# A change to a kernel

A Trainium2 kernel in raw Bass. Each change is traced through the code before it is run; then its result is given, and at the end why.

## The inputs

From the reference program:

~~~python
kernel_name = 'mk_adj_preln_d2_adj_r2_5ba231'
_drawn_inputs = setup_inputs
def setup_inputs(seed: int=0):
    np.random.seed(seed)
    _w = jnp.asarray
    def _rec_inputs():
        import jax
        import jax.numpy as jnp
        _gk = jax.random.key(seed)
        x = -0.0002928 + 1 * jax.random.normal(jax.random.fold_in(_gk, 1), (8, 1024, 256), jnp.float32)
        _a = jax.random.bernoulli(jax.random.fold_in(_gk, 2), 0.00195312, (1024, 1024))
        _a = jnp.logical_or(_a, jnp.swapaxes(_a, -1, -2))
        _a = jnp.logical_or(_a, jnp.eye(1024, dtype=bool))
        adj = _a.astype(jnp.int32)
        return (x, adj)
    x, adj = _rec_inputs()
    def _L0_gnn_setup():
        import jax, jax.numpy as jnp
        import numpy as np
        D_MODEL = 256
        NUM_HEADS = 8
        D_HEAD = D_MODEL // NUM_HEADS
        B, N = (4, 1024)
        key = jax.random.key(seed)
        ks = jax.random.split(key, 10)
        s = 1.0 / np.sqrt(D_MODEL)
        inp = {'h': jax.random.normal(ks[0], (B, N, D_MODEL), dtype=jnp.float32), 'adj': jax.random.randint(ks[1], (N, N), 0, 2, dtype=jnp.int32), 'Wq': jax.random.uniform(ks[2], (D_MODEL, D_MODEL), jnp.float32, -s, s), 'bq': jax.random.uniform(ks[3], (D_MODEL,), jnp.float32, -s, s), 'Wk': jax.random.uniform(ks[4], (D_MODEL, D_MODEL), jnp.float32, -s, s), 'bk': jax.random.uniform(ks[5], (D_MODEL,), jnp.float32, -s, s), 'Wv': jax.random.uniform(ks[6], (D_MODEL, D_MODEL), jnp.float32, -s, s), 'bv': jax.random.uniform(ks[7], (D_MODEL,), jnp.float32, -s, s), 'Wo': jax.random.uniform(ks[8], (D_MODEL, D_MODEL), jnp.float32, -s, s), 'bo': jax.random.uniform(ks[9], (D_MODEL,), jnp.float32, -s, s)}
        return inp
    _L0_gnn_all = _L0_gnn_setup()
    _L0_gnn_in = {k: v for k, v in _L0_gnn_all.items() if k in ('Wq', 'bq', 'Wk', 'bk', 'Wv', 'bv', 'Wo', 'bo')}
    del _L0_gnn_all
    def _L1_gnn_setup():
        import jax, jax.numpy as jnp
        import numpy as np
        B, K, DIN, DOUT = (32, 64, 256, 256)
        key = jax.random.key(seed)
        k1, k2, k3, k4 = jax.random.split(key, 4)
        x = jax.random.normal(k1, (B, K, DIN), dtype=jnp.float32)
        adj = jax.random.randint(k2, (K, K), 0, 2, dtype=jnp.int32)
        W = jax.random.normal(k3, (DOUT, 2 * DIN), dtype=jnp.float32) * 0.02
        b = jax.random.normal(k4, (DOUT,), dtype=jnp.float32) * 0.02
        return {'x': x, 'adj': adj, 'W': W, 'b': b}
    _L1_gnn_all = _L1_gnn_setup()
    _L1_gnn_in = {k: v for k, v in _L1_gnn_all.items() if k in ('W', 'b')}
    del _L1_gnn_all
    return {'x': x, 'adj': adj, 'L0_gnn_Wq': _L0_gnn_in['Wq'], 'L0_gnn_bq': _L0_gnn_in['bq'], 'L0_gnn_Wk': _L0_gnn_in['Wk'], 'L0_gnn_bk': _L0_gnn_in['bk'], 'L0_gnn_Wv': _L0_gnn_in['Wv'], 'L0_gnn_bv': _L0_gnn_in['bv'], 'L0_gnn_Wo': _L0_gnn_in['Wo'], 'L0_gnn_bo': _L0_gnn_in['bo'], 'L1_gnn_W': _L1_gnn_in['W'], 'L1_gnn_b': _L1_gnn_in['b']}
def setup_inputs(seed=0):
    import zlib
    import numpy as np
    out = dict(_drawn_inputs(seed))
    spreads = {}
    factors = {'L0_gnn_Wq': 5.952,
     'L0_gnn_bq': 8.0,
     'L0_gnn_Wk': 5.825,
     'L0_gnn_bk': 8.0,
     'L0_gnn_bv': 2.727}
    for name, (base, spread) in spreads.items():
        noise = np.random.default_rng([zlib.crc32(name.encode()), seed]).standard_normal(out[name].shape)
        drawn = base * np.exp(spread * noise) if base else spread * noise
        out[name] = jnp.asarray(drawn.astype(out[name].dtype))
    for name, factor in factors.items():
        out[name] = (out[name] * factor).astype(out[name].dtype)
    return out
~~~

## The kernel

This version passes the check below. Parts that the changes do not touch are left out, as marked.

~~~python
from contextlib import ExitStack
import concourse.bass as bass
from concourse import mybir
F32 = mybir.dt.float32
F16 = mybir.dt.float16
F8 = mybir.dt.float8e4
BF16 = mybir.dt.bfloat16
I32 = mybir.dt.int32
ALU = mybir.AluOpType
ACT = mybir.ActivationFunctionType
B, N, D = 8, 1024, 256
HEADS, DH = 8, 32
P = 128
NT = N // P
KC = D // P
GH = P // DH
QB = 4
QK_DMAS = 2 * 4
UNITS = HEADS * NT
BLOCKS = UNITS // 8
W_SCALE = 64.0
SCALE = float(DH) ** -0.5
EPS = 1e-5
NEG = -1e30
WQ, WK, WV, WO, WI = 0, D, 2 * D, 3 * D, 4 * D
W_COLS = 6 * D
TERMS = [(0, 0), (0, 1), (1, 0)]
def unit(u):
    return u // 32, u // 8 % QB, u // 2 % GH, u % 2
def block_of(k):
    return k % BLOCKS // QB, k % QB
FRONT = ((22, 25, 27, 29), (30, 33, 35, 37), (36, 39, 41, 43), (42, 45, 47, 49))
TAIL = ((50, 57, 59, 61), (1, 8, 9, 11), (3, 11, 13, 17), (10, 17, 19, 21))
SUMS = (23, 28, 31, 36, 51, 53, 55, 57)
PV = (10, 10, 12, 12, 14, 14, 16, 16)
KT = 6
FRONT_ALONE = (8, 9, 18), (10, 11, 19), (12, 13, 20), (14, 15, 21)
SECOND = 1, 3, 5, 7
LOAD_SECOND_LATE = 12, 13, 14, 15, 16, 17, 18, 19
TAIL_ALONE = (None, (1, 8, 9, 10), (2, 11, 12, 13), (5, 14, 15, 16))
SUMS_ALONE = tuple(range(17, 25))
PV_ALONE = (10, 10, 10, 10, 11, 11, 11, 11)
ADJ = (11, 12, 13, 14, 16, 17, 18, 19)
ADJ_LOADS = (0, 9, 11, 13, 13, 14, 15, 15)
WEIGHTS_HI = 5, 11
WEIGHTS_LO = 8, 13
BIASES = 22
LOAD_SECOND = (4, 6, 8, 10, 13, 15, 17, 19)
LOAD_FIRST = (40, 41, 42, 43, 44, 45, 46, 47), (52, 53, 54, 55, 56, 57, 58, 59)
LOAD_V = 1, 21
LOAD_V_LATE = 6, 21
class Plan:
    def __init__(self, prev, own, front, front_steps=FRONT, tail_steps=TAIL, sums=SUMS, last_pv=PV, steps=UNITS, flip=0,
                 kinds="qkv", second=()):
        self.prev, self.own, self.front = prev, own, front
# ... lines 56 to 75 left out
    def turn_step(self, job):
        return self.front_steps[job[1]][0] if job[0] == "front" else self.tail_steps[job[1]][1]
    def turns_at(self, s):
        done = [self.turn_step(j) - 2 if j[0] == "front" else self.tail_steps[j[1]][0] + 1 for j in self.norms]
        return [i for i, at in enumerate(done) if at == s]
    def fill(self, kind, index):
        return [p[1:] for p in self.pieces].index((kind, index)) + 1
    def last_reader(self, job):
        return self.fill("v", job[1]) if job[0] == "front" else self.fill("m", 2 * job[1] + 1)
    def messages(self, tile):
        return [p[2] for p in self.pieces if p[1] == "m"].index(tile) + 1
    def projected(self, kind, index):
        return self.projections.index((kind, index))
    def piece_at(self, s, kind, offset=0):
        return [p[2] for p in self.pieces if p[0] == s - offset and p[1] == kind]
    def norms_at(self, s, offset):
        return [(i, j) for i, j in enumerate(self.norms) if self.turn_step(j) == s - offset]
    def exists(self, i):
        return self.prev if i < 0 else self.own
    def unit_at(self, s, offset=0):
        return [u for u in (s - offset,) if self.exists(u) and u < UNITS]
    def sums_at(self, s):
        return [k for k in range(-1, BLOCKS) if self.exists(k) and 8 * k + 9 == s]
    def pv_at(self, s, offset=0):
        found = []
        for k in range(-2, BLOCKS):
            tiles = [t for t in range(NT) if 8 * k + (self.last_pv if k == -1 else PV)[t] == s - offset]
            if self.exists(k) and tiles:
                found.append((k, tiles))
        return found
    def blocks_at(self, s, offset):
        return [k for k, tiles in self.pv_at(s, offset) if tiles[-1] == NT - 1]
# ... lines 108 to 131 left out
    def __init__(self, plan, sems, earlier=None):
        self.plan, self.sems = plan, sems
        self.before = earlier.plan if earlier else None
        self.next = None
        if earlier:
            earlier.next = self
        self.base = dict.fromkeys(sems, 0)
        if earlier:
            for name in sems:
                self.base[name] = earlier.base[name] + self.before.totals().get(name, 0)
    def known(self, name, n):
        return n > 0 or self.before is not None and name in self.before.totals()
    def count(self, name, n):
        return self.sems[name], self.base[name] + n
def buffer_before(u):
    u_of_batch = u % UNITS
    if u_of_batch == UNITS - 1:
        return u - UNITS
    return u - 3 if u_of_batch >= 3 else u - 4
def gnn_kernel(nc, x, adj, w_t, b_qk, b_v, b_o, b_msg, ident, qk_dram, v_dram, out):
    qk_other = nc.dram_tensor("qk_other", (2, 2, KC, P, N), F16, kind="Internal").ap()
    v16_dram = nc.dram_tensor("v16_next", (2, (NT - KT) * P, D), F16, kind="Internal").ap()
    with ExitStack() as ctx:
        def sb(name, shape, dt):
            return ctx.enter_context(nc.sbuf_tensor(name, shape, dt))
        def pb(name, shape, dt):
            return ctx.enter_context(nc.psum_tensor(name, shape, dt))
# ... lines 159 to 168 left out
        deg_scaled = sb("deg_scaled", [P, NT], F32)
# ... lines 170 to 194 left out
        m32 = sb("m32", [P, 2, 2 * D], F32)
        base = sb("base", [P, NT, D], F32)
# ... lines 197 to 207 left out
        side_ps = pb("side_ps", [P, 512], F32)
        sems = {}
        def sem(name):
            sems[name] = ctx.enter_context(nc.semaphore(name))
            return sems[name]
# ... lines 213 to 220 left out
        s_degscaled = sem("s_degscaled")
# ... lines 222 to 284 left out
        sems = {name: sem(f"s_{name}") for name in round_sems}
        def x1_of(m):
            return base[:, 2 * m:2 * m + 2, :]
        def rows_of_qk(eng, batch, g, done, which, rows, nodes=slice(0, N)):
            part, to = ((rows // 2, q_op), (rows % 2, k_op))[which]
            eng.dma_start(to[DH * rows:DH * rows + DH, GH * g:GH * g + GH, nodes],
                          qk_of[batch % 2][which, part, g].rearrange("(h p) n -> p h n", p=DH)[:, :, nodes]
                          ).then_inc(done, 16)
        def h_lo(eng, r, order):
            eng.wait_ge(*r.count("hhi", order + 1))
            eng.tensor_tensor(h16[:, 1, :, :], h32[:, :, :], h16[:, 0, :, :],
                              ALU.subtract).then_inc(r.sems["hlo"], 1)
        def halves_of(kind, n):
            return qk16[:, "qk".index(kind) if kind in "qk" else n % 2, :, :, :]
        def qk_lo(eng, r, kind, n):
            halves = halves_of(kind, n)
            eng.wait_ge(*r.count("qkhi", r.plan.projected(kind, n) + 1))
            eng.tensor_tensor(halves[:, 1, :, :], qk32[:, :, :], halves[:, 0, :, :],
                              ALU.subtract).then_inc(r.sems["qklo"], 1)
        def o_lo(eng, r, k):
            g, qb = block_of(k)
            at = slice(2 * P * qb, 2 * P * qb + 2 * P)
            eng.wait_ge(*r.count("ohi", k + 1))
            eng.tensor_tensor(o16[:, 1, g, at], o32[:, :], o16[:, 0, g, at],
                              ALU.subtract).then_inc(r.sems["olo"], 1)
        def copied(plan, kind, index):
            return m32[:, plan.copies.index((kind, index)) % 2, :]
        def message_lo(eng, r, tile):
            copy = m32[:, r.plan.copies.index(("m", tile)) % 2, :]
            eng.wait_ge(*r.count("msghi", r.plan.messages(tile)))
            eng.tensor_tensor(msg16[:, tile, 1, :], copy[:, D:2 * D], msg16[:, tile, 0, :],
                              ALU.subtract).then_inc(r.sems["msglo"], 1)
        def add_own_bias(eng, r, order, tile):
            i = r.plan.messages(tile)
            eng.wait_ge(*r.count("ownbias", i))
            eng.wait_ge(*r.count("relu", order + 1))
            eng.tensor_tensor(base[:, tile, :], base[:, tile, :], own_bias[:, :], ALU.add).then_inc(r.sems["self"], 1)
        def own_terms(eng, r, tile):
            i = r.plan.messages(tile)
            eng.wait_ge(*r.count("m32", i))
            eng.wait_ge(*r.count("self", i))
            eng.tensor_tensor(base[:, tile, :], base[:, tile, :], copied(r.plan, "m", tile)[:, 0:D],
                              ALU.add).then_inc(r.sems["base"], 1)
        def probs_of(u):
            if u % UNITS == UNITS - 1:
                return msg16[:, NT // 2:NT, :, :].rearrange("p t a c -> p (t a c)").bitcast(F32)
            return probs[:, u % UNITS % 3, :]
        def turned_of(r, job):
            if r is SETUP:
                return base[:, 2 * job[1]:2 * job[1] + 2, :].rearrange("p t c -> p (t c)").bitcast(F16).rearrange(
                    "p (a t c n) -> p a t c n", a=2, t=2, c=KC)
            return h_t[:, (r.plan.norms.index(job) + r.plan.flip) % 2, :, :, :, :]
        x_late = msg16[:, NT // 2:NT, :, :].rearrange("p t a c -> p (t a c)").bitcast(F32).rearrange(
            "p (n t c) -> p n t c", n=2, t=2)
        def normed(r, order, job):
            if job[0] == "tail":
                return x1_of(job[1])[:, :, :]
            if r is SETUP and order >= 2:
                return x_late[:, order - 2, :, :]
            return x_in[:, (order + r.plan.flip) % 2, :, :]
        def side_bank(plan, kind, index):
            return side_ps if plan.own or plan.fill(kind, index) % 2 == 0 else s_ps[:, 1, 512:1024]
        x_t = x.rearrange("b (t p) c -> b p t c", p=P)
# ... lines 348 to 354 left out
        SETUP = Round(front_only, sems)
        ROUNDS = [Round(Plan(prev=False, own=True, front=True, second=SECOND), sems, SETUP)]
# ... lines 357 to 361 left out
        REST = Round(Plan(prev=True, own=False, front=False, tail_steps=TAIL_ALONE, sums=SUMS_ALONE,
# ... lines 363 to 365 left out
        def _(sp):
            def load_x(r, i, b):
                kind, n = r.plan.norms[i]
                plan, place = (r.plan, i - 2) if i >= 2 else (r.before, i - 2)
                if plan:
# ... lines 371 to 373 left out
                    else:
                        done = plan.tails.index(m) + 1 - (0 if i >= 2 else len(plan.tails))
                        sp.wait_ge(*r.count("x1done", done))
                batch = b + 1 if kind == "front" else (b if n == 0 else b - 1)
                sp.dma_start(x_in[:, (i + r.plan.flip) % 2, :, :],
                             x_t[bass.ds(batch, 1), :, 2 * n:2 * n + 2, :].rearrange("b p t c -> p (b t) c")
                             ).then_inc(r.sems[("x0", "x1")[(i + r.plan.flip) % 2]], 16)
            def turn_h(r, order):
# ... lines 382 to 385 left out
                elif order >= 2:
                    sp.wait_ge(*r.count("side", r.plan.last_reader(r.plan.norms[order - 2])))
                elif r.before is not SETUP:
                    read = r.before.last_reader(r.before.norms[order - 2])
                    sp.wait_ge(*r.count("side", read - len(r.before.pieces)))
                sp.dma_start_transpose(turned_of(r, r.plan.norms[order]).rearrange("p a t c n -> p (a t c) n"),
                                       h16[:, :, :, :].rearrange("p a t c -> p (a t c)")
                                       ).then_inc(r.sems["ht"], 16)
            def keep_qk(r, n, which, b):
                if n == 0 and r.known("qk1", 0):
                    sp.wait_ge(*r.count("qk1", 0))
                sp.wait_ge(*r.count("qklo", r.plan.projected("qk"[which], n) + 1))
                sp.dma_start(qk_of[(b + 1) % 2][which].rearrange("a g p n -> p (a g) n")[:, :, 2 * P * n:2 * P * n + 2 * P],
                             qk16[:, which, :, :, :].rearrange("p a g n -> p (a g) n")
                             ).then_inc(r.sems[("qkept", "kkept")[which]], 16)
            def keep_group(r, kind, n):
                sp.wait_ge(*r.count("qklo", r.plan.projected(kind, n) + 1))
                for which in range(2):
                    sp.dma_start(qk_of[0][which, :, "fs".index(kind)].rearrange("a p n -> p a n")[:, :, 2 * P * n:2 * P * n + 2 * P],
                                 halves_of(kind, n)[:, :, which, :]).then_inc(r.sems[("qkept", "kkept")[n % 2]], 16)
# ... lines 406 to 418 left out
            def load_qk(batch, g, done, which, rows, nodes=slice(0, N)):
                rows_of_qk(sp, batch, g, done, which, rows, nodes)
            def load_v(r, g):
                sp.wait_ge(*r.count("vkept", 0))
                if r.known("pv", 0):
                    sp.wait_ge(*r.count("pv", (-QB, 0)[g]))
                sp.dma_start(v_op[:, g, :, :], v_rows[:, 0:KT, P * g:P * g + P]).then_inc(r.sems[("vop0", "vop1")[g]], 16)
                sp.dma_start(v_op16[:, g, :, :, :].rearrange("p a t c -> p (a t) c"),
                             v16_rows.rearrange("p a t c -> p (a t) c")[:, :, P * g:P * g + P]
                             ).then_inc(r.sems[("vhop0", "vhop1")[g]], 16)
            def turn_probs(r, u):
                _, _, hh, qt = unit(u % UNITS)
                k = u // 8
                sp.wait_ge(*r.count("plo", u + 1))
                if u % 8 == 0 and r.known("pv", k - 1):
                    sp.wait_ge(*r.count("pv", k - 1))
                sp.dma_start_transpose(
                    probs_t16[:, k % 2, hh, :, :, P * qt:P * qt + P].rearrange("p a t q -> p (a t) q"),
                    probs16[:, u % 4, :, :].rearrange("p a n -> p (a n)")
                ).then_inc(r.sems[f"pt{u % 4}"], 16)
            def store(r, i, b):
                sp.wait_ge(*r.count("result", 2 * i + 2))
                sp.dma_start(out_t[bass.ds(b - 1, 1), :, 2 * i:2 * i + 2, :].rearrange("b p t c -> p (b t) c"),
                             base[:, 2 * i:2 * i + 2, :]).then_inc(r.sems[("stored0", "stored1", "stored", "stored")[i]], 16)
            def load_weights(i):
                at = (slice(0, WV), slice(WV, W_COLS))[i]
                sp.dma_start(w_raw[:, :, at], w_t.rearrange("(c p) n -> p c n", p=P)[:, :, at]).then_inc(s_wload[i], 16)
            def load_adj(t):
                sp.dma_start(adj_raw[:, t, :], adj[P * t:P * t + P, :]).then_inc(s_adjload[t], 16)
            def load_biases():
                sp.dma_start(bias_v, b_v.rearrange("o (c p) -> p (o c)", p=P),
                             allow_slow_non_contiguous=True).then_inc(s_const, 16)
                for to, of in ((bias_o, b_o), (bias_msg, b_msg)):
                    sp.dma_start(to[:, :], of.to_broadcast([P, D])).then_inc(s_const, 16)
            def a_round(r, b):
                for s in range(r.plan.steps):
                    for u in r.plan.unit_at(s, 2):
                        turn_probs(r, u)
                    load_second = LOAD_SECOND_LATE if r.plan.second else LOAD_SECOND
                    if r.plan.own and s in load_second:
                        i = load_second.index(s)
                        if i == 0 and r.plan.second:
                            sp.wait_ge(*r.count("qkept", 64))
                            sp.wait_ge(*r.count("kkept", 64))
                        elif i == 0:
                            sp.wait_ge(*r.count("scores", 0))
                        load_qk(b, 1, r.sems["qk1"], 1 - i // 4, i % 4)
                    for half in range(2):
                        if r.plan.own and r.plan.front and s in LOAD_FIRST[half]:
                            i = LOAD_FIRST[half].index(s)
                            if i == 0:
                                sp.wait_ge(*r.count("qkept", 16 * r.plan.second + 32 * half + 32))
                                sp.wait_ge(*r.count("kkept", 16 * r.plan.second + 32 * half + 32))
                                sp.wait_ge(*r.count("scores", UNITS // 2))
                            load_qk(b + 1, 0, r.sems["qk0"], 1 - i // 4, i % 4, slice(N // 2 * half, N // 2 * half + N // 2))
                    for g in range(KC):
                        if r.plan.own and s == (LOAD_V_LATE if r.plan.second else LOAD_V)[g]:
                            load_v(r, g)
                    for i in r.plan.turns_at(s):
                        if r is SETUP and i < 2:
                            continue
                        if i + 2 < len(r.plan.norms):
                            load_x(r, i + 2, b)
                        elif r.next:
                            load_x(r.next, i + 2 - len(r.plan.norms), b + 1)
                    for order, _ in r.plan.norms_at(s, -1):
                        turn_h(r, order)
                        if r is SETUP and order == 0:
                            load_weights(1)
                    if r is SETUP:
                        for t in range(1, NT):
                            if ADJ_LOADS[t] == s:
                                load_adj(t)
                        if s == ADJ_LOADS[NT - 1]:
                            load_biases()
                    for kind in "fs":
                        for n in r.plan.piece_at(s, kind, 2):
                            keep_group(r, kind, n)
                    for n in r.plan.piece_at(s, "q", 2):
                        keep_qk(r, n, 0, b)
                    for n in r.plan.piece_at(s, "k", 2):
                        keep_qk(r, n, 1, b)
                    for n in r.plan.piece_at(s, "v", 2):
                        keep_v(r, n)
                    if r is SETUP and s == FRONT_ALONE[3][1] + 3:
                        sp.wait_ge(*r.count("qkept", 64))
                        sp.wait_ge(*r.count("kkept", 64))
                        for rows in range(4):
                            load_qk(0, 0, r.sems["qk0"], 0, rows)
                    for i in r.plan.piece_at(s, "a", 2):
                        if i % 2:
                            store(r, i // 2, b)
# ... lines 511 to 522 left out
        def _(pe):
            def adj_transposes(t):
                pe.wait_ge(s_adj16, t + 1)
                if t >= 2:
                    pe.wait_ge(s_adjt, t - 1)
                bank = t_ps[:, t % 2, :].bitcast(F16)
                for j in range(NT):
                    mm = pe.transpose(bank[:, P * j:P * j + P], adj16[:, t % 2, P * j:P * j + P], ident16)
                mm.then_inc(s_adjtp, 1)
# ... lines 532 to 547 left out
            def transposes(r, u):
                pe.wait_ge(*r.count("exp", u + 1))
                for half in range(2):
                    if r.known("copy0", u):
                        pe.wait_ge(*r.count(("copy0", "copy1")[half], u))
                    for j in range(min(4, KT - 4 * half)):
                        k = 4 * half + j
                        mm = pe.transpose(t_ps[:, half, P * j:P * j + P], probs_of(u)[:, P * k:P * k + P],
                                          ident32[:, :])
                    mm.then_inc(r.sems["tp"], 1)
# ... lines 558 to 581 left out
                            mm = pe.matmul(o_ps[at, 0:2 * P], v_op16[:, g, v_part, t - KT, at],
                                           probs_t16[:, k % 2, hh, p_part, t - KT, :],
                                           start=False, stop=(t == NT - 1 and i == 2))
                if tiles[-1] == NT - 1:
                    mm.then_inc(r.sems["pv"], 1)
            def turn_inverse(r, k):
                pe.wait_ge(*r.count("inv", k + 1))
                for qt in range(2):
                    mm = pe.transpose(o_ps[:, 2 * P + P * qt:2 * P + P * qt + P],
                                      inv_sum[:, qt, :, :].rearrange("p h d -> p (h d)"), ident32[:, :])
                mm.then_inc(r.sems["invtp"], 1)
            def bank_read(r, kind, index):
                at = r.plan.fill(kind, index) - (1 if r.plan.own else 2)
                if at < 0:
                    return
                if at == 0:
                    if r.before:
                        pe.wait_ge(*r.count("m32" if r.before.own else "v32", 0))
                    return
                _, before, i = r.plan.pieces[at - 1]
                if before in "qkfs":
                    pe.wait_ge(*r.count("qk32", r.plan.projected(before, i) + 1))
                elif before == "v":
                    pe.wait_ge(*r.count("v32", i + 1))
                elif before == "o":
                    pe.wait_ge(*r.count("x1done", r.plan.tails.index(i) + 1))
                elif before == "m":
                    pe.wait_ge(*r.count("m32", r.plan.messages(i)))
                else:
                    pe.wait_ge(*r.count("sum32", i + 1))
            def q_or_k(r, n, which):
                bank = side_bank(r.plan, "qk"[which], n)
                turned = turned_of(r, ("front", n))
                if which == 0:
                    pe.wait_ge(*r.count("ht", 16 * (r.plan.norms.index(("front", n)) + 1)))
                bank_read(r, "qk"[which], n)
                for g in range(KC):
                    col = (WQ, WK)[which] + P * g
                    for i, (w_part, h_part) in enumerate(TERMS):
                        for c in range(KC):
                            mm = pe.matmul(bank[:, 2 * P * g:2 * P * g + 2 * P], w16[:, w_part, c, col:col + P],
                                           turned[:, h_part, :, c, :], start=(i + c == 0), stop=(i == 2 and c == KC - 1))
                mm.then_inc(r.sems["side"], 1)
            def group_of_q_and_k(r, kind, n):
                bank = side_bank(r.plan, kind, n)
                turned = turned_of(SETUP, ("front", n))
                if kind == "f":
# ... lines 629 to 632 left out
                for which in range(2):
                    col = (WQ, WK)[which] + P * "fs".index(kind)
                    for i, (w_part, h_part) in enumerate(TERMS):
                        for c in range(KC):
                            mm = pe.matmul(bank[:, 2 * P * which:2 * P * which + 2 * P], w16[:, w_part, c, col:col + P],
                                           turned[:, h_part, :, c, :], start=(i + c == 0), stop=(i == 2 and c == KC - 1))
                mm.then_inc(r.sems["side"], 1)
            def v_pair(r, n):
                bank = side_bank(r.plan, "v", n)
# ... lines 642 to 646 left out
                for t in range(2):
                    for i, (h_part, w_part) in enumerate(TERMS):
                        for c in range(KC):
                            mm = pe.matmul(bank[:, D * t:D * t + D], turned[:, h_part, t, c, :],
                                           w16[:, w_part, c, WV:WV + D], start=(i + c == 0),
                                           stop=(i == 2 and c == KC - 1))
                mm.then_inc(r.sems["side"], 1)
            def output_product(r, m):
                bank = side_bank(r.plan, "o", m)
                done = QB + m + 1 - (BLOCKS if m else 0)
                pe.wait_ge(*r.count("ohi", done))
                pe.wait_ge(*r.count("olo", done))
                bank_read(r, "o", m)
                for t in range(2):
                    at = (2 * m + t) * P
                    for i, (o_part, w_part) in enumerate(TERMS):
                        for c in range(KC):
                            mm = pe.matmul(bank[:, D * t:D * t + D], o16[:, o_part, c, at:at + P],
                                           w16[:, w_part, c, WO:WO + D], start=(i + c == 0),
                                           stop=(i == 2 and c == KC - 1))
                mm.then_inc(r.sems["side"], 1)
            def messages(r, tile):
                bank = side_bank(r.plan, "m", tile)
                turned = turned_of(r, ("tail", tile // 2))
                if tile % 2 == 0:
                    pe.wait_ge(*r.count("ht", 16 * (r.plan.norms.index(("tail", tile // 2)) + 1)))
                bank_read(r, "m", tile)
                for i, (h_part, w_part) in enumerate(TERMS):
                    for c in range(KC):
                        mm = pe.matmul(bank[:, :], turned[:, h_part, tile % 2, c, :], w16[:, w_part, c, WI:WI + 2 * D],
                                       start=(i + c == 0), stop=(i == 2 and c == KC - 1))
                mm.then_inc(r.sems["side"], 1)
            def bias_of_v():
                pe.wait_ge(s_biasvhi, 1)
                pe.wait_ge(s_biasvlo, 1)
                for i, (v_part, w_part) in enumerate(TERMS):
                    for c in range(KC):
                        mm = pe.matmul(o_ps[:, 0:D], o16[:, v_part, c, 0:P], w16[:, w_part, c, WO:WO + D],
                                       start=(i + c == 0), stop=(i == 2 and c == KC - 1))
                mm.then_inc(s_biasps, 1)
            def neighbour_sums(r, i):
                bank = side_bank(r.plan, "a", i)
                bank_read(r, "a", i)
                for j in range(NT):
                    if i == 0 and j >= NT // 2:
                        pe.wait_ge(*r.count("msghi", r.plan.messages(j)))
                        pe.wait_ge(*r.count("msglo", r.plan.messages(j)))
                    for part in range(2):
                        mm = pe.matmul(bank[:, 0:D], adj_t[:, j, P * i:P * i + P], msg16[:, j, part, :],
                                       start=(j + part == 0), stop=(j == NT - 1 and part == 1))
                mm.then_inc(r.sems["side"], 1)
# ... lines 698 to 713 left out
            def a_round(r):
                for s in range(r.plan.steps):
                    if r.plan.own:
                        scores(r, s)
                    for u in r.plan.unit_at(s, 2):
                        transposes(r, u)
                    for k, tiles in r.plan.pv_at(s):
                        times_v(r, k, tiles)
                    for k in r.plan.blocks_at(s, 0):
                        turn_inverse(r, k)
                    side(r, s)
                    if r is SETUP and s - 1 in ADJ:
                        adj_transposes(ADJ.index(s - 1))
                    if r is SETUP and s == BIASES:
                        bias_of_v()
# ... lines 729 to 734 left out
        def _(act):
            def adj_float(t):
                act.wait_ge(s_adjload[t], 16)
                if t >= 2:
                    act.wait_ge(s_adjtp, t - 1)
                nc.scalar.activation(adj16[:, t % 2, :], adj_raw[:, t, :], ACT.Copy,
                                     accum_out=deg[:, t:t + 1]).then_inc(s_adj16, 1)
            def weight_hi(i):
                at = (slice(0, WV), slice(WV, W_COLS))[i]
                act.wait_ge(s_wload[i], 16)
                nc.scalar.activation(w16[:, 0, :, at], w_raw[:, :, at], ACT.Copy, scale=W_SCALE).then_inc(s_whi, 1)
            def exponentials(r, u):
                act.wait_ge(*r.count("masked", u + 1))
                at = probs_of(u)
                nc.scalar.activation(at, at, ACT.Exp, bias=neg_max[:, u:u + 1], scale=-1.0,
                                     accum_out=row_sum[:, u:u + 1]).then_inc(r.sems["exp"], 1)
            def copy_half(r, u):
                _, _, hh, qt = unit(u % UNITS)
                act.wait_ge(*r.count("tp", 2 * u + 1))
                if r is ROUNDS[0] and u == 0:
                    act.wait_ge(s_mask, NT)
                nc.scalar.copy(probs_t[:, u // 8 % 2, hh, 0:4, P * qt:P * qt + P],
                               t_ps[:, 0, :].rearrange("p (k q) -> p k q", k=4)).then_inc(r.sems["copy0"], 1)
            def copy_inverse(r, k):
                act.wait_ge(*r.count("invtp", k + 1))
                if r.known("ohi", k):
                    act.wait_ge(*r.count("ohi", k))
                    act.wait_ge(*r.count("olo", k))
                nc.scalar.copy(o32[:, :], o_ps[:, 2 * P:4 * P]).then_inc(r.sems["invt"], 1)
# ... lines 764 to 775 left out
            def copy_qk(r, n, which):
                bank = side_bank(r.plan, "qk"[which], n)
                act.wait_ge(*r.count("side", r.plan.fill("qk"[which], n)))
                done = r.plan.projected("qk"[which], n)
                act.wait_ge(*r.count("qkhi", done))
                act.wait_ge(*r.count("qklo", done))
                for g in range(KC):
                    op = nc.scalar.activation(qk32[:, g, :], bank[:, 2 * P * g:2 * P * g + 2 * P],
                                              ACT.Identity, bias=bias_qk[:, which, g:g + 1],
                                              scale=(SCALE if which == 0 else 1.0) / W_SCALE)
                op.then_inc(r.sems["qk32"], 1)
            def copy_group(r, kind, n):
                bank = side_bank(r.plan, kind, n)
                g = "fs".index(kind)
                act.wait_ge(*r.count("side", r.plan.fill(kind, n)))
                done = r.plan.projected(kind, n)
                if r.known("qkhi", done):
                    act.wait_ge(*r.count("qkhi", done))
                    act.wait_ge(*r.count("qklo", done))
                else:
                    act.wait_ge(s_biases, 1)
# ... lines 797 to 801 left out
            def copy_v(r, n):
                bank = side_bank(r.plan, "v", n)
                act.wait_ge(*r.count("side", r.plan.fill("v", n)))
                copy_buffer_free(r, r.plan.copies.index(("v", n)))
                if 2 * n >= KT:
                    act.wait_ge(*r.count("qkept", 64 + 16 * r.plan.second))
                    nc.scalar.activation(v16[:, 0, :, :].rearrange("p t c -> p (t c)"), bank[:, :], ACT.Copy,
                                         scale=1.0 / W_SCALE).then_inc(r.sems["vhi"], 1)
                nc.scalar.activation(copied(r.plan, "v", n), bank[:, :], ACT.Copy,
                                     scale=1.0 / W_SCALE).then_inc(r.sems["v32"], 1)
            def copy_buffer_free(r, use):
                plan = r.plan if use >= 2 else r.before
                at = r.plan.pieces[r.plan.fill(*r.plan.copies[use]) - 1][0]
                if not plan:
                    return
                kind, i = plan.copies[use - 2]
                if kind == "m":
                    done = plan.messages(i) - (0 if use >= 2 else 2 * len(plan.tails))
                    act.wait_ge(*r.count("base", done))
                    act.wait_ge(*r.count("msglo", done))
                elif kind == "v":
                    if 2 * i < KT:
                        act.wait_ge(*r.count("vkept", 16 * (i + 1) - (0 if use >= 2 else 64)))
                    else:
                        act.wait_ge(*r.count("vlo", 1 - (0 if use >= 2 else 1)))
                else:
                    act.wait_ge(*r.count("result", i + 1 - (0 if use >= 2 else NT)))
            def copy_messages(r, tile):
                bank = side_bank(r.plan, "m", tile)
                use = r.plan.copies.index(("m", tile))
                act.wait_ge(*r.count("side", r.plan.fill("m", tile)))
                copy_buffer_free(r, use)
                if r is ROUNDS[0] and tile == 0:
                    act.wait_ge(s_degscaled, 1)
                nc.scalar.activation(m32[:, use % 2, 0:D], bank[:, 0:D], ACT.Copy, scale=deg_scaled[:, tile:tile + 1])
                nc.scalar.copy(m32[:, use % 2, D:2 * D], bank[:, D:2 * D]).then_inc(r.sems["m32"], 1)
            def spread_own_bias(r, tile):
                i = r.plan.messages(tile)
                if i > 1:
                    act.wait_ge(*r.count("self", i - 1))
                elif r.known("self", 0):
                    act.wait_ge(*r.count("self", 0))
                nc.scalar.activation(own_bias[:, :], bias_msg[:, :], ACT.Copy, scale=deg[:, tile:tile + 1]
                                     ).then_inc(r.sems["ownbias"], 1)
            def copy_sums(r, i):
                bank = side_bank(r.plan, "a", i)
                use = r.plan.copies.index(("a", i))
                act.wait_ge(*r.count("side", r.plan.fill("a", i)))
                copy_buffer_free(r, use)
                nc.scalar.activation(m32[:, use % 2, 0:D], bank[:, 0:D], ACT.Copy,
                                     scale=1.0 / W_SCALE).then_inc(r.sems["sum32"], 1)
            def side(r, s):
                for kind in "fs":
                    for n in r.plan.piece_at(s, kind):
# ... lines 856 to 873 left out
            def a_round(r):
                for s in range(r.plan.steps):
                    for u in r.plan.unit_at(s, 2):
                        copy_half(r, u)
                    for k in r.plan.blocks_at(s, 1):
                        copy_inverse(r, k)
                    if r.plan.own:
                        exponentials(r, s)
                    if r is SETUP and s in WEIGHTS_HI:
                        weight_hi(WEIGHTS_HI.index(s))
                    side(r, s)
                    if r is SETUP and s in ADJ:
                        adj_float(ADJ.index(s))
                    if r is SETUP and s == FRONT_ALONE[3][1] + 4:
                        act.wait_ge(*r.count("qkept", 64))
                        act.wait_ge(*r.count("kkept", 64))
                        for rows in range(4):
                            rows_of_qk(act, 0, 0, r.sems["qk0"], 1, rows)
# ... lines 892 to 896 left out
        def _(dve):
            def adj_turned(t):
                dve.wait_ge(s_adjtp, t + 1)
                nc.vector.tensor_copy(adj_t[:, :, P * t:P * t + P],
                                      t_ps[:, t % 2, :].bitcast(F16).rearrange("p (j q) -> p j q", j=NT),
                                      saturate=False).then_inc(s_adjt, 1)
            def weight_lo(i):
                at = (slice(0, WV), slice(WV, W_COLS))[i]
                dve.wait_ge(s_whi, i + 1)
                nc.vector.scalar_tensor_tensor(out=w16[:, 1, :, at], in0=w_raw[:, :, at], scalar=W_SCALE, in1=w16[:, 0, :, at],
                                               op0=ALU.mult, op1=ALU.subtract).then_inc(s_wlo, 1)
                if i == 0:
                    dve.wait_ge(s_biasqk, 16)
                    nc.vector.tensor_scalar(bias_qk[:, 0, :], bias_qk[:, 0, :], SCALE, None, ALU.mult).then_inc(s_biases, 1)
            def bias_of_v():
                dve.wait_ge(s_const, 16 * 3)
# ... lines 913 to 937 left out
            def copy_half(r, u):
                _, _, hh, qt = unit(u % UNITS)
                dve.wait_ge(*r.count("tp", 2 * u + 2))
                if r is ROUNDS[0] and u == 0:
                    dve.wait_ge(s_mask, NT)
                nc.vector.tensor_copy(probs_t[:, u // 8 % 2, hh, 4:KT, P * qt:P * qt + P],
                                      t_ps[:, 1, 0:(KT - 4) * P].rearrange("p (k q) -> p k q", k=KT - 4)
                                      ).then_inc(r.sems["copy1"], 1)
            def probs_hi(r, u):
                turned = f"pt{u % 4}"
                dve.wait_ge(*r.count("exp", u + 1))
                if r.known(turned, u // 4):
                    dve.wait_ge(*r.count(turned, 16 * (u // 4)))
                nc.vector.tensor_copy(probs16[:, u % 4, 0, :], probs_of(u)[:, KT * P:N]).then_inc(r.sems["phi"], 1)
            def inverse_sums(r, k):
                dve.wait_ge(*r.count("exp", 8 * k + 8))
                if r.known("inv", k):
                    dve.wait_ge(*r.count("inv", k))
                at = 8 * (k % BLOCKS)
                nc.vector.reciprocal(inv_unit[:, :], row_sum[:, at:at + 8]).then_inc(r.sems["invunit"], 1)
            def normalise(r, k):
                g, qb = block_of(k)
                at = slice(2 * P * qb, 2 * P * qb + 2 * P)
                dve.wait_ge(*r.count("invt", k + 1))
                nc.vector.tensor_tensor(o32[:, :], o_ps[:, 0:2 * P], o32[:, :], ALU.mult).then_inc(r.sems["o32"], 1)
                dve.wait_ge(*r.count("o32", k + 1))
                nc.vector.tensor_copy(o16[:, 0, g, at], o32[:, :]).then_inc(r.sems["ohi"], 1)
# ... lines 965 to 977 left out
            def negative_mean(r, order):
                at = slice(2 * order, 2 * order + 2)
                dve.wait_ge(*r.count("rstd", order + 1))
                nc.vector.scalar_tensor_tensor(out=neg_mean[:, at], in0=mean_var[:, at, 0], scalar=-1.0,
                                               in1=rstd[:, at], op0=ALU.mult, op1=ALU.mult).then_inc(r.sems["negmean"], 1)
            def h_hi(r, order):
                dve.wait_ge(*r.count("relu", order + 1))
                if r.known("ht", order):
                    dve.wait_ge(*r.count("ht", 16 * order))
                nc.vector.tensor_copy(h16[:, 0, :, :], h32[:, :, :]).then_inc(r.sems["hhi"], 1)
# ... lines 988 to 1000 left out
            def first_residual(r, m):
                bank = side_bank(r.plan, "o", m)
                order = r.plan.tails.index(m)
                norm = r.plan.norms.index(("tail", m))
                dve.wait_ge(*r.count("side", r.plan.fill("o", m)))
                dve.wait_ge(*r.count("xbias", order + 1))
                if m == 0 and r.plan.prev:
                    dve.wait_ge(*r.count("stored0", 16))
                elif m == 1 and r.known("stored1", 0):
                    dve.wait_ge(*r.count("stored1", 0))
                elif m and r.known("stored", 0):
                    dve.wait_ge(*r.count("stored", 0))
                nc.vector.scalar_tensor_tensor(
                    out=x1_of(m)[:, :, :], in0=bank[:, :].rearrange("p (t c) -> p t c", t=2),
                    scalar=1.0 / W_SCALE, in1=x_in[:, (norm + r.plan.flip) % 2, :, :], op0=ALU.mult, op1=ALU.add).then_inc(r.sems["x1done"], 1)
                dve.wait_ge(*r.count("x1done", order + 1))
            def message_hi(r, tile):
                dve.wait_ge(*r.count("m32", r.plan.messages(tile)))
                copy = m32[:, r.plan.copies.index(("m", tile)) % 2, :]
                nc.vector.tensor_copy(msg16[:, tile, 0, :], copy[:, D:2 * D]).then_inc(r.sems["msghi"], 1)
            def side(r, s):
                for k in r.plan.blocks_at(s, 1):
                    normalise(r, k)
                    if not r.plan.own:
                        o_lo(dve, r, k)
                for order, job in r.plan.norms_at(s, -6):
                    statistics(r, order, job)
                for order, _ in r.plan.norms_at(s, -5):
                    negative_mean(r, order)
                for order, _ in r.plan.norms_at(s, r.plan.split):
                    h_hi(r, order)
                    if not r.plan.own:
                        h_lo(dve, r, order)
                for kind in "fsqk":
                    for n in r.plan.piece_at(s, kind, 1):
                        qk_hi(r, kind, n)
                        if not r.plan.own:
                            qk_lo(dve, r, kind, n)
                for tile in r.plan.piece_at(s, "m", 1):
                    message_hi(r, tile)
                    if not r.plan.own:
                        message_lo(dve, r, tile)
                        own_terms(dve, r, tile)
                for m in r.plan.piece_at(s, "o"):
                    first_residual(r, m)
            def a_round(r):
                for s in range(r.plan.steps):
                    if r.plan.own:
                        mask_scores(r, s)
                    if r is SETUP and s in WEIGHTS_LO:
                        weight_lo(WEIGHTS_LO.index(s))
                    if r is SETUP and s == BIASES:
                        bias_of_v()
                    for k in r.plan.sums_at(s):
                        inverse_sums(r, k)
                    for u in r.plan.unit_at(s, 2):
                        copy_half(r, u)
                    for u in r.plan.unit_at(s, 1):
                        probs_hi(r, u)
                    side(r, s)
                    if r is SETUP and s - 1 in ADJ:
                        adj_turned(ADJ.index(s - 1))
# ... lines 1063 to 1069 left out
        def _(pool):
            def inverse_deviation(r, order):
                at = slice(2 * order, 2 * order + 2)
                pool.wait_ge(*r.count("moments", 2 * order + 2))
                nc.gpsimd.tensor_scalar(var_eps[:, at], mean_var[:, at, 1], 1.0, EPS, ALU.mult,
                                        ALU.add).then_inc(r.sems["vareps"], 1)
                pool.wait_ge(*r.count("vareps", order + 1))
                nc.gpsimd.tensor_tensor(rstd[:, at], var_eps[:, at], minus_half[:, :], ALU.pow).then_inc(r.sems["rstd"], 1)
            def adj_mask(t):
                pool.wait_ge(s_adjload[t], 16)
                nc.gpsimd.tensor_scalar(mask_add[:, t, :], adj_raw[:, t, :], 0.0, NEG, ALU.is_equal,
                                        ALU.mult).then_inc(s_mask, 1)
            def repeat_inverse(r, k):
                pool.wait_ge(*r.count("invunit", k + 1))
                if r.known("olo", k):
                    pool.wait_ge(*r.count("ohi", k))
                    pool.wait_ge(*r.count("olo", k))
                units = inv_unit[:, :].rearrange("p (h q) -> p q h", q=2)
                nc.gpsimd.tensor_copy(inv_sum[:, :, :, :],
                                      units[:, :, :, None].to_broadcast([P, 2, GH, DH])).then_inc(r.sems["inv"], 1)
            def v_lo(r, n):
                pool.wait_ge(*r.count("v32", n + 1))
                pool.wait_ge(*r.count("vhi", 1))
                nc.gpsimd.tensor_tensor(v16[:, 1, :, :], copied(r.plan, "v", n).rearrange("p (t c) -> p t c", t=2),
                                        v16[:, 0, :, :], ALU.subtract).then_inc(r.sems["vlo"], 1)
            def x_bias(r, m):
                norm = r.plan.norms.index(("tail", m))
                pool.wait_ge(*r.count(("x0", "x1")[(norm + r.plan.flip) % 2], 16 * (norm // 2 + 1)))
                if r is ROUNDS[0] and m == 0:
                    pool.wait_ge(s_biaso, 1)
                for t in range(2):
                    op = nc.gpsimd.tensor_tensor(x_in[:, (norm + r.plan.flip) % 2, t, :], x_in[:, (norm + r.plan.flip) % 2, t, :], bias_o[:, :],
                                                 ALU.add)
                op.then_inc(r.sems["xbias"], 1)
            def probs_lo(r, u):
                pool.wait_ge(*r.count("phi", u + 1))
                nc.gpsimd.tensor_tensor(probs16[:, u % 4, 1, :], probs_of(u)[:, KT * P:N], probs16[:, u % 4, 0, :],
                                        ALU.subtract).then_inc(r.sems["plo"], 1)
            def result(r, i):
                pool.wait_ge(*r.count("sum32", i + 1))
                if i == 0:
                    pool.wait_ge(*r.count("base", r.plan.messages(NT - 1)))
                nc.gpsimd.tensor_tensor(base[:, i, :], base[:, i, :], m32[:, r.plan.copies.index(("a", i)) % 2, 0:D],
                                        ALU.add).then_inc(r.sems["result"], 1)
            def side(r, s):
                if r.plan.own:
# ... lines 1116 to 1121 left out
                if r.plan.own:
                    for order, _ in r.plan.norms_at(s, r.plan.split):
                        h_lo(pool, r, order)
                    for kind in "sq":
                        for n in r.plan.piece_at(s, kind, 1):
                            qk_lo(pool, r, kind, n)
                for n in r.plan.piece_at(s, "v", 1):
                    if 2 * n >= KT:
                        v_lo(r, n)
                for t in range(2):
                    for order, job in r.plan.norms_at(s, t):
                        if job[0] == "tail":
                            add_own_bias(pool, r, order, 2 * job[1] + t)
                if r.plan.own:
                    for n in r.plan.piece_at(s, "k", 1):
                        qk_lo(pool, r, "k", n)
                    for tile in r.plan.piece_at(s, "m", 1):
                        message_lo(pool, r, tile)
                        own_terms(pool, r, tile)
                for i in r.plan.piece_at(s, "a", 1):
                    result(r, i)
            def a_round(r):
                for s in range(r.plan.steps):
                    for u in r.plan.unit_at(s, 1):
                        probs_lo(r, u)
                    side(r, s)
                    for k in r.plan.sums_at(s):
                        repeat_inverse(r, k)
                    if r is SETUP and s - 1 in ADJ:
                        adj_mask(ADJ.index(s - 1))
            nc.gpsimd.memset(minus_half[:, :], -0.5).then_inc(s_half, 1)
            pool.wait_ge(s_half, 1)
            a_round(SETUP)
            for r in ROUNDS:
                a_round(r)
            a_round(REST)
            for name, value in REST.plan.totals().items():
                pool.wait_ge(*REST.count(name, value))
def kernel(x, adj, L0_gnn_Wq, L0_gnn_bq, L0_gnn_Wk, L0_gnn_bk, L0_gnn_Wv, L0_gnn_bv, L0_gnn_Wo, L0_gnn_bo,
           L1_gnn_W, L1_gnn_b):
# ... lines 1162 to 1164 left out
    W = np.asarray(L1_gnn_W)
# ... lines 1166 to 1175 left out
    args = [nc.dram_tensor(n, a.shape, mybir.dt.from_np(a.dtype), kind="ExternalInput").ap()
            for n, a in arrays.items()]
    qk_dram = nc.dram_tensor("qk_next", (2, 2, KC, P, N), F16, kind="Internal").ap()
    v_dram = nc.dram_tensor("v_next", (N, D), F32, kind="Internal").ap()
    result = nc.dram_tensor("out", (B, N, D), F32, kind="ExternalOutput").ap()
# ... lines 1181 to 1184 left out
~~~

## The check

Each version is built for the chip and then run in the instruction-level simulator with its race detector on. The run must end, and the outputs must be finite and agree with the reference within bounds. A version can fail by a data race, a semaphore race, a deadlock, NaN or inf, wrong values, a read of memory that it has not written, or a refusal by the build. The simulator fills memory that was never written with NaN and refuses most reads of bytes that still belong to an earlier tile. The race detector takes semaphore waits and drains, with what follows from them, as order. Queue order serves between TensorE's matmuls and transposes, except in the row-tile case below; on another engine it does not order a compute instruction's write after an earlier compute instruction's read, whatever the distance. It also counts as data races, when nothing orders them, two engines on one PSUM bank and 32-partition quadrant, reads included; two matmuls from different row tiles of one tiling mode into one bank and quadrant; and two Pool instructions in which different Q7 cores both read or both write the same 16 partitions, the cores being counted from each operand's start partition. A wait on an engine's compute instruction covers its earlier compute instructions. Most reads of SBUF or PSUM bytes last written under another tensor's name are refused, padding included.

## Change 1, to the kernel above

~~~diff
--- before.py
+++ after.py
@@ -320,11 +320,14 @@
             eng.wait_ge(*r.count("relu", order + 1))
             eng.tensor_tensor(base[:, tile, :], base[:, tile, :], own_bias[:, :], ALU.add).then_inc(r.sems["self"], 1)
         def own_terms(eng, r, tile):
+            bank = side_bank(r.plan, "m", tile)
             i = r.plan.messages(tile)
-            eng.wait_ge(*r.count("m32", i))
+            eng.wait_ge(*r.count("side", r.plan.fill("m", tile)))
             eng.wait_ge(*r.count("self", i))
-            eng.tensor_tensor(base[:, tile, :], base[:, tile, :], copied(r.plan, "m", tile)[:, 0:D],
-                              ALU.add).then_inc(r.sems["base"], 1)
+            if r is ROUNDS[0] and tile == 0:
+                eng.wait_ge(s_degscaled, 1)
+            eng.scalar_tensor_tensor(out=base[:, tile, :], in0=bank[:, 0:D], scalar=deg_scaled[:, tile:tile + 1],
+                                     in1=base[:, tile, :], op0=ALU.mult, op1=ALU.add).then_inc(r.sems["base"], 1)
         def probs_of(u):
             if u % UNITS == UNITS - 1:
                 return msg16[:, NT // 2:NT, :, :].rearrange("p t a c -> p (t a c)").bitcast(F32)
@@ -597,6 +600,8 @@
                 if at == 0:
                     if r.before:
                         pe.wait_ge(*r.count("m32" if r.before.own else "v32", 0))
+                        if r.before.own:
+                            pe.wait_ge(*r.count("base", 0))
                     return
                 _, before, i = r.plan.pieces[at - 1]
                 if before in "qkfs":
@@ -607,6 +612,7 @@
                     pe.wait_ge(*r.count("x1done", r.plan.tails.index(i) + 1))
                 elif before == "m":
                     pe.wait_ge(*r.count("m32", r.plan.messages(i)))
+                    pe.wait_ge(*r.count("base", r.plan.messages(i)))
                 else:
                     pe.wait_ge(*r.count("sum32", i + 1))
             def q_or_k(r, n, which):
@@ -817,7 +823,6 @@
                 kind, i = plan.copies[use - 2]
                 if kind == "m":
                     done = plan.messages(i) - (0 if use >= 2 else 2 * len(plan.tails))
-                    act.wait_ge(*r.count("base", done))
                     act.wait_ge(*r.count("msglo", done))
                 elif kind == "v":
                     if 2 * i < KT:
@@ -831,9 +836,6 @@
                 use = r.plan.copies.index(("m", tile))
                 act.wait_ge(*r.count("side", r.plan.fill("m", tile)))
                 copy_buffer_free(r, use)
-                if r is ROUNDS[0] and tile == 0:
-                    act.wait_ge(s_degscaled, 1)
-                nc.scalar.activation(m32[:, use % 2, 0:D], bank[:, 0:D], ACT.Copy, scale=deg_scaled[:, tile:tile + 1])
                 nc.scalar.copy(m32[:, use % 2, D:2 * D], bank[:, D:2 * D]).then_inc(r.sems["m32"], 1)
             def spread_own_bias(r, tile):
                 i = r.plan.messages(tile)
@@ -1037,10 +1039,10 @@
                         if not r.plan.own:
                             qk_lo(dve, r, kind, n)
                 for tile in r.plan.piece_at(s, "m", 1):
+                    own_terms(dve, r, tile)
                     message_hi(r, tile)
                     if not r.plan.own:
                         message_lo(dve, r, tile)
-                        own_terms(dve, r, tile)
                 for m in r.plan.piece_at(s, "o"):
                     first_residual(r, m)
             def a_round(r):
@@ -1137,7 +1139,6 @@
                         qk_lo(pool, r, "k", n)
                     for tile in r.plan.piece_at(s, "m", 1):
                         message_lo(pool, r, tile)
-                        own_terms(pool, r, tile)
                 for i in r.plan.piece_at(s, "a", 1):
                     result(r, i)
             def a_round(r):
~~~

### Trace

1. Hunks, in order.
 - `own_terms`: input moves from `m32[..., 0:D]` to PSUM `bank[:, 0:D]`. It waits on `side` at the tile's fill, on `self`, and on `s_degscaled` for the first tile. It no longer waits on `m32`. It writes `base` and increments `base`.
 - `bank_read`, `at == 0`: adds a wait on `base` at count 0 when the earlier round owns units.
 - `bank_read`, kind `"m"`: adds a wait on `base`.
 - `copy_buffer_free`: drops the `base` wait, keeps `msglo`.
 - `copy_messages`: drops the `s_degscaled` wait and the activation into `m32[:, use % 2, 0:D]`; keeps the copy of `bank[:, D:2 * D]`.
 - DVE `side`: calls `own_terms(dve, ...)` before `message_hi` in every round.
 - Pool `side`: drops `own_terms(pool, ...)`.

2. Legality of the new instruction. VectorE `scalar_tensor_tensor` takes `in0` fp32 [128, 256] from PSUM, `in1` from SBUF `base`, and a [128, 1] fp32 scalar from SBUF. The output is SBUF. Only one tensor input is in PSUM, which the Trainium skill's PSUM page allows. `first_residual` has the same form with an immediate. Output and `in1` are the same bytes at the same places, element for element. Legal.

3. Which bank is it? `side_ps` is [P, 512] F32, 2048 bytes per partition, which is exactly one bank. `s_ps[:, 1, 512:1024]` is likewise a 512-element span. Columns 0:256 and 256:512 of `bank` therefore share one bank, and both operands use all four quadrants.

4. Who reads that bank after the matmuls of one message tile?
 - ACT, `copy_messages`: waits `side` at `fill("m", tile)`, then `copy_buffer_free`, then reads `bank[:, D:2 * D]` and increments `m32`.
 - DVE, `own_terms`: waits `side` at the same fill and `self` at `i`, then reads `bank[:, 0:D]`.
 In the version before, ACT alone read it, by two instructions on one queue. Is anything ordering the two engines now? The direct candidates are `m32` toward DVE and `base` toward ACT. `own_terms` has lost the `m32` wait, and `message_hi`, which does wait on `m32`, now comes after it. ACT's remaining wait for the buffer is `msglo` for use - 2, an older tile or none.

5. Indirect order from ACT's copy to DVE, first trip. In ROUNDS[0], tail m = 0 has steps (50, 57, 59, 61). PE issues `messages` for tile 0 at step 59. DVE reaches `own_terms` at step 60, since its pieces use offset 1.
 - `self`, count 1: Pool's `add_own_bias` for tile 0 sits at `norms_at(57, 0)`. It waits `ownbias` 1 and `relu`. `spread_own_bias` reads `bias_msg` and `deg`, and needs nothing of the message. Its call on ACT is in the left-out lines, but Pool asks for it at step 57, two steps before the product.
 - `side` at the fill comes from PE, before ACT's copy.
 No wait here names the completion of ACT's copy.

6. Could another wait in DVE's step 60 carry it?
 - `copy_half(58)` waits `tp`. PE's `transposes(58)` waits `exp` for 58 and `copy0` for the previous unit; ACT's `copy_half(57)` is at step 59, ahead of its `side(59)`.
 - `probs_hi(59)` waits `exp` for 59. ACT runs `exponentials(r, 59)` before `side(r, 59)`, so that completion precedes the copy.
 - `normalise` waits `invt`, but `blocks_at(s, 1)` holds at 17, 25, ..., 57, not 60.
 - `inverse_sums` holds at 9, 17, ..., 57, not 60.
 - `mask_scores(60)` is left out. Its natural source is PE's `scores(60)`, issued before PE's `side(60)`, the place where a `bank_read` of tile 0 could first occur. The body of `scores` is left out as well.
 - q/k pieces of this round end by step 49, so no `qk_hi` falls at 60.
 Nothing printed orders ACT's copy of tile 0 before DVE's read.

7. The reverse order, DVE's read before ACT's copy, at the same tile. ACT's copy waits for `side` only, plus `msglo` of an older use. The `base` increment of this tile is taken by PE's next `bank_read`, after both reads. So neither direction is ordered.

8. A middle trip: tail m = 1, steps (1, 8, 9, 11). The product for tile 2 is at 9 and `own_terms` at 10. `self` comes from Pool at step 8. DVE's `probs_hi(9)` waits `exp` 9, which again precedes ACT's `side(9)`. Same pair, again concurrent.

9. The last trip: REST, TAIL_ALONE (5, 14, 15, 16) for m = 3. There are no exponentials of its own. `own_terms(dve)` at 16 waits `side` and `self`; ACT's copy of tile 6 waits `side`. `message_hi` waits `m32` only afterwards. In REST the bank alternates between `side_ps` and `s_ps`, yet each tile's two reads stay in the same one.

10. Does a deadlock come first? PE's `bank_read` after tile 0 waits `base` 1, from DVE step 60. The next message is at PE step 61. DVE at step 60 needs `scores(60)` and `transposes(58)`, both issued by PE earlier. At REST, PE step 16 waits for tile 6's `base`, from DVE's step 16, whose `side` fill was met at PE step 15. `self` comes from Pool at step 14. No cycle appears in the printed lines.

11. The removed waits. The `base` wait in `copy_buffer_free` protected `m32[:, :, 0:D]` from overwrite while it was read. Message copies no longer write those columns, and `own_terms` no longer reads them. `copy_v` and `copy_sums` write 0:D, after `vkept`, `vlo` or `result` where those were the previous users. `msghi` is covered by `msglo`, because `message_lo` waits on `msghi`. This one closes.
 PE's overwrite of the bank waits for both `m32` and `base`, so write-after-read is covered on both readers.
 Pool's `result` waits `base` at `messages(NT - 1)`, now a real cross-engine order onto DVE. That closes too.
 The values keep the same product and sum, up to rounding.

12. Weighing. The fault is two different engines, ScalarE and VectorE, reading one PSUM bank on the same quadrants with no wait between them. The skill's PSUM page says such a collision covers reads against reads and disjoint columns, and calls for a guard by bank and quadrant. The check counts it as a data race. It stands at the first message tile, independent of data. Nothing found is met earlier. The forecast is a PSUM bank conflict between `copy_messages` on ACT and `own_terms` on DVE; the only remaining doubt is an unseen wait in `mask_scores` or `scores`.

Verdict before the run: it fails with a data race (chance of passing: 4 in 100).

### Result

The version failed with a data race.

~~~text
PsumBankConflict: PSUM bank conflict (core 0): DVE READ(side_ps) and the earlier Activation READ(side_ps) both use PSUM bank 7, partitions 0-31, and nothing orders them: the earlier instruction is Activation instruction #201 and engine DVE is only synchronized with Activation instructions through #200.
Prior Instruction I-16055 : ACT TensorCopy wait:S[s_vkept]>=112 out=[dt.float32@m32_set+256:[[1024, 128], [1, 256]]] in=[dt.float32@side_ps_set+256:[[512, 128], [1, 256]]]  update:S[s_m32]++1
Current Instruction I-20054 : DVE TensorScalarPtr wait:S[s_degscaled]>=1 out=[dt.float32@base_set:[[2048, 128], [1, 256]]] in=[dt.float32@side_ps_set:[[512, 128], [1, 256]], dt.float32@deg_scaled_set:[[8, 128], [1, 1]], dt.float32@base_set:[[2048, 128], [1, 256]]] op0=AluOpType.mult reverse0=False op1=AluOpType.add reverse1=False apply_transpose=False is_tensor_scalar_addr=False is_scalar_tensor_tensor=True is_tensor_tensor_scan=False negate_second_output=False  update:S[s_base]++1
Prior Instruction Traceback:
  File
~~~

## Trying a fix

Steps 4 to 6 found this fault: the DVE TensorScalarPtr of `own_terms` and ACT's TensorCopy of `copy_messages`, instruction #201, both read `side_ps`, bank 7; DVE is synchronized through #200 only. The repair restores `own_terms`' removed `m32` wait, whose increment that copy itself makes.

~~~diff
--- before.py
+++ after.py
@@ -324,4 +324,5 @@
             i = r.plan.messages(tile)
             eng.wait_ge(*r.count("side", r.plan.fill("m", tile)))
+            eng.wait_ge(*r.count("m32", i))
             eng.wait_ge(*r.count("self", i))
             if r is ROUNDS[0] and tile == 0:
~~~

Each message tile's DVE read of the bank now follows ACT's read, and PE overwrites the bank only after `base`. `message_hi` already waited on the same `m32` count in the same DVE step, and ACT's copy waits on nothing of that step, so no cycle should arise. The risk left is a fault hidden behind the first one, in the left-out lines or in the removed `base` wait; the printed readers of `m32` are covered by `msglo`, `vkept`, `vlo` and `result`. Chance of passing: 88 in 100.

The patched version passed the check.

The pass confirms that `eng.wait_ge(*r.count("m32", i))` supplies the missing order and that no second fault was hidden behind it; the patched version was not run on a chip. It cures the fault. It gives up the overlap of the two reads, while `own_terms` stays on VectorE with the bank as its input. The `side` wait kept beside it is redundant, since ACT's copy already waits for that fill.

## Why change 1 failed

The check's rule decides: two engines on one PSUM bank and quadrant, reads included, must be ordered. Before the change, ScalarE alone read the message's bank, with two instructions of `copy_messages`, and `own_terms` read `m32` instead.

A chip would be harmed where the reads overlap (not run). The Trainium skill's PSUM page reports `PSUM_COLLISION`, and mostly wrong data, for ScalarE-read against VectorE-read, disjoint columns included.

The trace in hindsight. The trace's forecast was right, and steps 4 to 6 decided it.

False details:
- Steps 4 and 7, "`msglo` for use - 2, an older tile or none" and "plus `msglo` of an older use": for tile 0 in `ROUNDS[0]` the previous user is a v copy, so ACT waits on `vkept` up to 112, that is 64 + 16 * 3.
- Step 10, "PE step 16 waits for tile 6's `base`": REST uses `fill - 2`, so tile 7 waits on the piece two back, tile 5.

The piece order rests on the left-out `__init__`. The failing run settles the doubt about `mask_scores` and `scores` for this pair: neither gave an order.

To carry over. When a PSUM read moves to another engine, check that it is ordered against every other engine's access to that bank and quadrant, reads included, not just after the matmul, even when the columns are disjoint.
